# A change to a kernel

A Trainium2 kernel in raw Bass. Each change is traced through the code before it is run; then its result is given, and at the end why.

## The inputs

From the reference program:

~~~python
kernel_name = 'mk_decoder_postln_d1_seqx_r8_c2f9c2'
~~~

The reference program's inputs, by name, type and shape:

~~~text
x: float32 [4, 256, 128]
ctx_1024: float32 [4, 512, 128]
mask_1x1xSxS2_bk1: bool [1, 1, 256, 512]
L0_attn_Q: float32 [16, 64, 128]
L0_attn_K: float32 [16, 64, 128]
L0_attn_V: float32 [16, 64, 128]
L0_attn_O: float32 [128, 1024]
L0_xattn_Wq: float32 [128, 128]
L0_xattn_bq: float32 [128]
L0_xattn_Wk: float32 [128, 128]
L0_xattn_bk: float32 [128]
L0_xattn_Wv: float32 [128, 128]
L0_xattn_bv: float32 [128]
L0_xattn_Wo: float32 [128, 128]
L0_xattn_bo: float32 [128]
L0_ffn_norm_weight: float32 [128]
L0_ffn_gate_w: float32 [8, 128]
L0_ffn_w1: float32 [8, 256, 128]
L0_ffn_b1: float32 [8, 256]
L0_ffn_w2: float32 [8, 128, 256]
L0_ffn_b2: float32 [8, 128]
~~~

## The kernel

This version passes the check below. Parts that the changes do not touch are left out, as marked.

~~~python
from contextlib import ExitStack
import concourse.bass as bass
from concourse import mybir
F32 = mybir.dt.float32
BF16 = mybir.dt.bfloat16
U8 = mybir.dt.uint8
U32 = mybir.dt.uint32
I32 = mybir.dt.int32
ALU = mybir.AluOpType
ACT = mybir.ActivationFunctionType
AX = mybir.AxisListType
B, S, D = 4, 256, 128
SK = 512
H, DH = 16, 64
XH, XD = 16, 8
E, F = 8, 256
P = 128
QT = S // P
KT = SK // P
TILES = B * QT
# ... lines 21 to 25 left out
LN_EPS = 1e-5
# ... lines 27 to 51 left out
class Plan:
    def __init__(self, tiles):
        self.tiles, self.n, self.t0 = tiles, len(tiles), tiles[0]
# ... lines 55 to 57 left out
        self.k0, self.width = tiles[0] * P, self.n * P
# ... lines 59 to 64 left out
def build(nc, x, ctx_in, mask, aQ, aK, aV, aO, Wq, bq, Wk, bk, Wv, bv, Wo, bo, norm_w, gate_w,
          w1, b1, w2, b2, c_ident, c_causal, c_rope, c_fill, c_iota, out):
    with ExitStack() as top:
        def sb(name, shape, dt=F32, scope=top):
            return scope.enter_context(nc.sbuf_tensor(name, shape, dt))
        def sem(name):
            return top.enter_context(nc.semaphore(name))
        x_n = sb("x_n", [P, TILES, D])
# ... lines 73 to 75 left out
        b2_n = sb("b2_n", [E, D])
        neghalf = sb("neghalf", [P, TILES])
        iota = sb("iota", [P, E])
        big = sb("big", [P, 2 * H * D])
        ps = [top.enter_context(nc.psum_tensor(f"ps{i}", [P, 512], F32)) for i in range(2)]
        ps2 = [top.enter_context(nc.psum_tensor(f"pd{i}", [P, 1024], F32)) for i in range(2)]
# ... lines 82 to 89 left out
        with ExitStack() as att:
            identb = sb("identb", [P, P], BF16, att)
            early_open = sb("early_open", [1, 1], I32, att)
            xw_T = sb("xw_T", [P, 4, D], scope=att)
            xws_T = sb("xws_T", [P, 2, D], scope=att)
            cols_s = sb("cols_s", [P, 2], scope=att)
            bv_bc = sb("bv_bc", [P, D], scope=att)
            bo_bc = sb("bo_bc", [P, D], scope=att)
# ... lines 98 to 101 left out
            x1b = sb("x1b", [P, TILES, D], scope=att)
            x1c = sb("x1c", [P, QT, D], scope=att)
            x1_T = sb("x1_T", [P, S], scope=att)
            z_T = sb("z_T", [P, 8, S], scope=att)
            o_T = sb("o_T", [P, 8, D], scope=att)
            rot = sb("rot", [P, 2, SK], scope=att)
            q_parts = sb("q_parts", [P, PARTS, S], BF16, att)
            res = sb("res", [P, QT, D], scope=att)
            stats = sb("stats", [P, QT, 6], scope=att)
            mv = sb("mv", [P, QT, 2], scope=att)
            rstd = sb("rstd", [P, QT], scope=att)
# ... lines 113 to 117 left out
def out_proj(nc, bank, z_T, o_T, q):
    for j in range(8):
        last = nc.tensor.matmul(bank[:, q * D:(q + 1) * D], z_T[:, j, q * P:(q + 1) * P], o_T[:, j, :],
                                start=(j == 0), stop=(j == 7))
    return last
def moments(nc, ch, res, stats, mv, ready, passed):
    for q in range(QT):
        ch.link(nc.vector.bn_stats(stats[:, q, :], res[:, q, :]), passed=passed)
        last = nc.vector.bn_aggr(mv[:, q, :], stats[:, q, :])
    last.then_inc(ready, 1)
def normalise(nc, res, mv, rstd, dst, ready):
    for q in range(QT):
        last = nc.vector.tensor_scalar(dst[:, q, :], res[:, q, :], mv[:, q, 0:1], rstd[:, q:q + 1],
                                       ALU.subtract, ALU.mult)
    last.then_inc(ready, 1)
def both(row):
    return row.rearrange("p (a d) -> p a d", a=1).broadcast_to((P, QT, D))
# ... lines 135 to 139 left out
def q_round(eng, g, b, value, stored, loaded):
    q_parts, q_parts_d, q_op = g["q_parts"], g["q_parts_d"], g["q_op"]
    eng.dma_start(q_parts_d[b].rearrange("h d a k -> (h d) (a k)"),
                  q_parts[:, :, :].rearrange("p a k -> p (a k)")).then_inc(stored, 16)
    eng.wait_ge(stored, value)
# ... lines 145 to 148 left out
def row_scores_unit(nc, pe, g, plan, b, i, done):
    ps, q_op, k_op, identb, maskb = (g[k] for k in ("ps", "q_op", "k_op", "identb", "maskb"))
    h0, q = i // QT * plan.heads, i % QT
    for hh in range(plan.heads):
        dst = ps[i % 2][:, hh * plan.width:(hh + 1) * plan.width]
        ks = slice(plan.k0, plan.k0 + plan.width)
        nc.tensor.matmul(dst, identb[:, :], maskb[:, q, ks], start=True, stop=False)
        last = nc.tensor.matmul(dst, q_op[0:SROWS, h0 + hh, b * S + q * P:b * S + (q + 1) * P],
                                k_op[0:SROWS, b, h0 + hh, ks], start=False, stop=True)
# ... lines 158 to 163 left out
def self_block(nc, g):
# ... lines 165 to 169 left out
    (x_n, x1b, x1c, x1_T, ident, identb, xw_T, xws_T, cols, cols_s, bv_bc, bo_bc, b2_n, rope, maskb, mask_T, v_aug,
     neghalf, iota, ps, ps2, psx, k_parts_d, q_parts_d, k_op, q_op, z_T, o_T, rot, q_parts, big, ops_loaded, res,
     stats, mv, rstd) = (
        g[k] for k in ("x_n", "x1b", "x1c", "x1_T", "ident", "identb", "xw_T", "xws_T", "cols", "cols_s", "bv_bc",
                       "bo_bc", "b2_n", "rope", "maskb", "mask_T", "v_aug", "neghalf", "iota", "ps", "ps2", "psx",
                       "k_parts_d", "q_parts_d", "k_op", "q_op", "z_T", "o_T", "rot", "q_parts", "big",
                       "ops_loaded", "res", "stats", "mv", "rstd"))
    early_open, row_scores, row_max = g["early_open"], g["row_scores"], g["row_max"]
    with ExitStack() as st:
        def sb(name, shape, dt=F32):
            return st.enter_context(nc.sbuf_tensor(name, shape, dt))
        def sem(name):
            return g["top"].enter_context(nc.semaphore(name))
        qk_T = big[:, 0:H * D].rearrange("p (h d) -> p h d", h=H)
        v_n = big[:, H * D:2 * H * D].rearrange("p (t f) -> p t f", t=QT)
# ... lines 185 to 194 left out
        ctx_n = sb("ctx_n", [P, KT, D])
        ctx_T = sb("ctx_T", [P, SK])
        k_parts = sb("k_parts", [P, PARTS, SK], BF16)
        rows = sb("rows", [27, D])
        rows_s = sb("rows_s", [2, D])
# ... lines 200 to 205 left out
        xw_raw = prob_T[:, 0:4, 0:D]
# ... lines 207 to 222 left out
        dve_chain = sem("dve_chain"); dve_ln = sem("dve_ln"); dve_q = sem("dve_q"); pool_chain = sem("pool_chain")
# ... lines 224 to 278 left out
        psS = [ps2[0][:, 0:512], ps2[0][:, 512:1024], ps2[1][:, 0:512], ps2[1][:, 512:1024]]
# ... lines 280 to 284 left out
        def _(sp):
            half = lambda w, n: w[n * H // 2:(n + 1) * H // 2].rearrange("(j two) h m -> (two h) j m", two=2)
            xv = x.rearrange("b (t p) m -> p (b t) m", p=P)
            for n in range(2):
                sp.dma_start(q_raw[:, 4 * n:4 * n + 4, :], half(aQ, n)).then_inc(ld_qk[n], 16)
# ... lines 290 to 294 left out
            for n, w in enumerate((Wq, Wk, Wv, Wo)):
# ... lines 296 to 301 left out
            sp.dma_start(bv_bc[:, :], one(bv).broadcast_to((P, D))).then_inc(ld_bc, 16)
            sp.dma_start(bo_bc[:, :], one(bo).broadcast_to((P, D))).then_inc(ld_bc, 16)
            sp.dma_start(iota[:, :], c_iota.broadcast_to((P, E))).then_inc(ld_bc, 16)
# ... lines 305 to 309 left out
            def body(pl, plan):
# ... lines 311 to 313 left out
                ks = slice(plan.k0, plan.k0 + plan.width)
# ... lines 315 to 330 left out
            def program(plan):
                body(Place(0, True, False), plan)
                with sp.Fori(0, B - 2) as i:
# ... lines 334 to 337 left out
        def _(pool):
            pool.memset(neghalf[:, :], -0.5).then_inc(consts_ready, 1)
            pool.memset(v_aug[:, :, :, :, XD:XD + 1], 1.0).then_inc(consts_ready, 1)
            def body(pl):
                b = pl.b
                for h in range(H):
                    s = h % 4
                    pool.wait_ge(rinv_ready, b * H + h + 1)
                    nc.gpsimd.tensor_tensor(prob[:, s, 0:P], prob[:, s, 0:P],
                                            rinv[:, s, 0:1].broadcast_to((P, P)), ALU.mult)
                    nc.gpsimd.tensor_tensor(prob[:, s, P:3 * P], prob[:, s, P:3 * P],
                                            rinv[:, s, 1:2].broadcast_to((P, S)), ALU.mult).then_inc(prob_ready, 1)
                    if h == 8 and not pl.first:
                        ch = Steps(pool, pool_chain, b - 1, 1)
                        wait_alone(pool, passed, var_ready, b)
                        ch.link(nc.gpsimd.tensor_scalar(rstd[:, :], mv[:, :, 1], LN_EPS, None, ALU.add))
                        nc.gpsimd.tensor_tensor(rstd[:, :], rstd[:, :], neghalf[:, 0:QT],
                                                ALU.pow).then_inc(rstd_ready, 1)
                        ch.done()
            body(Place(0, True, False))
            with pool.Fori(0, B - 2) as i:
# ... lines 359 to 361 left out
        def _(act):
            half = lambda w, n: w[n * H // 2:(n + 1) * H // 2].rearrange("(j two) h m -> (two h) j m", two=2)
            for n in range(2):
                act.dma_start(k_raw[:, 4 * n:4 * n + 4, :], half(aK, n)).then_inc(ld_qk[n], 16)
            act.dma_start(ident[:, :], c_ident).then_inc(ld_id, 16)
            one = lambda v: v.rearrange("(a n) -> a n", a=1)
            for r0, n, v in ((0, 1, one(bq)), (1, 1, one(bk)), (2, 1, one(norm_w)), (3, E, gate_w),
                             (11, 2 * E, b1.rearrange("e (t p) -> (e t) p", p=P))):
# ... lines 370 to 427 left out
            def program(plan):
                for t in range(H):
                    step(Place(0, True, False), plan, t)
                with act.Fori(0, B - 2) as i:
# ... lines 432 to 437 left out
        def _(pe):
# ... lines 439 to 473 left out
            def item(pl, plan, name):
# ... lines 475 to 484 left out
                elif name == "ctx":
                    pe.wait_ge(ld_ctx, (b + 1) * 16)
                    for c, kt in enumerate(plan.tiles):
# ... lines 488 to 528 left out
                else:
                    pe.wait_ge(proj_act, pl.emptied("xt"))
                    for n, w in enumerate((xw_T[:, 0, :], xws_T[:, 0, :])):
                        last = nc.tensor.matmul(bank[:, n * S:(n + 1) * S], w, x1_T[:, :], start=True, stop=True)
                    last.then_inc(proj_ready, 1)
            def score_four(pl, h):
# ... lines 535 to 543 left out
                for g2 in range(2):
                    j = (h // 2 + g2) % 4
                    two = [(psS[2 * g2 + i], slice(DH * i, DH * (i + 1))) for i in range(2)]
# ... lines 547 to 562 left out
            def pv_four(pl, h):
# ... lines 564 to 570 left out
                for h2 in (h, h + 2):
                    pe.wait_ge(prob_T_copied, b * H + h2 + 2 + 2)
                    z = psZ[:, (h2 - h) * P:(h2 - h) * P + S]
                    two = [(h2 + i, slice(DH * i, DH * (i + 1))) for i in range(2)]
# ... lines 575 to 603 left out
            def program(plan):
                for t in range(H):
                    step(Place(0, True, False), plan, t)
                with pe.Fori(0, B - 2) as i:
# ... lines 608 to 613 left out
        def _(dve):
# ... lines 615 to 622 left out
            nc.vector.tensor_scalar(maskb[:, :, :], mask_raw[:, :, :], NEG_MASK, None, ALU.mult).then_inc(maskb_ready, 1)
# ... lines 624 to 646 left out
            def mask_scores(b, h):
# ... lines 648 to 650 left out
                nc.vector.tensor_tensor_reduce(prob[:, s, 0:P], psS[h % 4][:, 0:P], causal[:, P:2 * P], -1.0,
                                               3.0e38, ALU.add, ALU.min, nmax[:, s, 0:1])
                nc.vector.tensor_tensor_reduce(prob[:, s, P:3 * P], psS[h % 4][:, P:3 * P], causal[:, :], -1.0,
                                               3.0e38, ALU.add, ALU.min, nmax[:, s, 1:2]).then_inc(masked, 1)
# ... lines 655 to 658 left out
            def item(pl, plan, name, ch, chl, chq):
# ... lines 660 to 680 left out
                elif name in ("k0", "k1"):
# ... lines 682 to 688 left out
                    nc.vector.scalar_tensor_tensor(rot[:, n, 0:width], bank[:, 0:width], bias,
                                                   rope[:, n, plan.k0:plan.k0 + width], ALU.add,
                                                   ALU.mult).then_inc(proj_dve, 1)
                    if n == 1:
                        dve.wait_ge(proj_dve, pl.emptied("k1"))
                        r0, r1 = rot[:, 0, 0:width], rot[:, 1, 0:width]
                        ch.link(nc.vector.tensor_tensor(r0, r0, r1, ALU.add))
# ... lines 696 to 701 left out
                elif name == "cv":
                    heads = lambda v, t: v.rearrange("p (t h d) -> p t h d", t=t, h=XH)
                    nc.vector.tensor_tensor(v_aug[:, b, plan.t0:, :, 0:XD].rearrange("p t h d -> p t h d"),
                                            heads(bank[:, 0:width], plan.n),
                                            heads(bv_bc[:, :], 1).broadcast_to((P, plan.n, XH, XD)),
                                            ALU.add).then_inc(proj_dve, 1)
                elif name in ("o0", "o1"):
                    q = int(name[1])
                    nc.vector.tensor_tensor(res[:, q, :], bank[:, q * D:(q + 1) * D],
                                            x_n[:, bass.ds(2 * b - 2 + q, 1), :].rearrange("p a d -> p (a d)"),
                                            ALU.add).then_inc(proj_dve, 1)
                    if q == 1:
                        dve.wait_ge(proj_dve, pl.emptied("o1"))
                        moments(nc, chl, res, stats, mv, var_ready, passed)
                elif name == "q":
                    for n, bias in enumerate((cols, cols_s)):
                        last = nc.vector.scalar_tensor_tensor(rot[:, n, 0:S], bank[:, n * S:(n + 1) * S], bias[:, 0:1],
                                                              rope[:, n, 0:S], ALU.add, ALU.mult)
                    last.then_inc(proj_dve, 1)
            def body(pl, plan):
                b = pl.b
                ch = Steps(dve, dve_chain, b, 4)
                chl = Steps(dve, dve_ln, b - 1, 2)
                chq = Steps(dve, dve_q, b - 1, 4)
                for t in range(H + 4 if pl.last else H):
                    if t < H and t % 4 == 0:
                        mask_scores(b, t)
                    if t <= H and (t >= 1 or not pl.first):
                        invert(b, t - 1)
                    if t < H and t % 4 != 3:
                        mask_scores(b, t + 1)
                    if pl.last:
                        for rb, i in row_units(plan, t):
                            dve.wait_ge(row_scores, rb * plan.rows + i + 1)
                            row_max_unit(nc, g, plan, rb, i, row_max)
                    if t == 10 and not pl.first:
                        dve.wait_ge(rstd_ready, b)
                        normalise(nc, res, mv, rstd, x1c, x1_ready)
                        dve.wait_ge(x1_ready, b)
                        nc.vector.tensor_tensor(x1b[:, bass.ds(2 * b - 2, 2), :], x1c[:, :, :], both(bo_bc[:, :]),
                                                ALU.add)
                    if t == (13 if pl.last else 15) and not pl.first:
                        dve.wait_ge(proj_dve, pl.emptied("q"))
                        chq.link(nc.vector.tensor_tensor(rot[:, 0, 0:S], rot[:, 0, 0:S], rot[:, 1, 0:S], ALU.add))
                        dve.wait_ge(qparts_stored, (b - 1) * 16 + 1)
                        split_queries(nc, chq, rot, q_parts, qparts_ready)
                    if t == 15 and not pl.last:
                        dve.wait_ge(proj_ready, pl.made("v3"))
                        copy_xb(b + 1)
                    for name in pl.items(t):
                        if by(name) == "dve":
                            item(pl, plan, name, ch, chl, chq)
                ch.done()
                if not pl.first:
                    chl.done()
                    chq.done()
            take_y(0, 1, ps[0])
            take_y(1, 2, ps[1])
            copy_xb(0)
            take_y(2, 3, ps[0])
            take_y(3, 4, ps[1])
            def program(plan):
                body(Place(0, True, False), plan)
                with dve.Fori(0, B - 2) as i:
                    body(Place(i + 1, False, False), plan)
                body(Place(B - 1, False, True), plan)
            for_either(dve, early_open, program)
def mixture(nc, g, st, sem, c):
    passed = g["passed"]
    (x2_n, ident, cols, b2_n, neghalf, iota, ps, ps2, psx, out) = (
        g[k] for k in ("x2_n", "ident", "cols", "b2_n", "neghalf", "iota", "ps", "ps2", "psx", "out"))
    (t_n, t_T, w1_T, w2_T, w1_cur, old, t_copied, w_copied, w1c_ready, out_taken, z_copied, z_normed,
     x2c_copied) = (
        c[k] for k in ("t_n", "t_T", "w1_T", "w2_T", "w1_cur", "old", "t_copied", "w_copied", "w1c_ready",
                       "out_taken", "z_copied", "z_normed", "x2c_copied"))
    GATE_COL, B1_COL = 3, 11
    HALF = TOK // 2
    def sb(name, shape, dt=F32):
        return st.enter_context(nc.sbuf_tensor(name, shape, dt))
    logits = sb("logits", [P, TILES, E])
    top8 = sb("top8", [P, TILES, 8])
    idx8 = sb("idx8", [P, TILES, 8], U32)
    idx = sb("idx", [P, TILES, 2])
    gap = sb("gap", [P, TILES])
    tgap = sb("tgap", [P, TILES])
    wts = sb("wts", [P, 2, TILES])
    comb = sb("comb", [P, TILES, E])
    comb2 = sb("comb2", [P, TILES, E])
    hid = old[1].rearrange("p (s t n) -> p s t n", s=2, t=2)
    acc = old[2][:, 0:TILES * D].rearrange("p (t d) -> p t d", d=D)
    fin = old[2][:, TILES * D:2 * TILES * D].rearrange("p (t d) -> p t d", d=D)
    comb_T = old[3][0:E, 0:TOK]
    gate_T = old[3][0:E, TOK:2 * TOK]
    stats = sb("statsm", [P, TILES, 6])
    mv = sb("mvm", [P, TILES, 2])
    rstd = sb("rstdm", [P, TILES])
    gates = sem("gates"); gates_T = sem("gates_T"); gates_copied = sem("gates_copied"); gap_ready = sem("gap_ready")
    tgap_ready = sem("tgap_ready"); comb_ready = sem("comb_ready"); comb_turned = sem("comb_turned")
    comb_copied = sem("comb_copied"); bias_ready = sem("bias_ready")
    hid_ready = sem("hid_ready"); gelu_done = sem("gelu_done"); o_ready = sem("o_ready")
    o_added = sem("o_added"); varm_ready = sem("varm_ready"); rstdm_ready = sem("rstdm_ready")
    fin_ready = sem("fin_ready"); stored = sem("stored"); chain = sem("dvem_chain")
# ... lines 804 to 818 stand in the diff
            nc.gpsimd.tensor_copy(w1_cur[:, slot, :, :], w1_T[:, bass.ds(2 * e, 2), :]).then_inc(w1c_ready, 1)
# ... lines 820 to 831 stand in the diff
            nc.scalar.activation(w1_cur[:, e, :, :], w1_T[:, 2 * e:2 * e + 2, :], ACT.Copy).then_inc(w1c_ready, 1)
        act.sem_inc(gelu_done, 4)
        def take_gates(hf):
            act.wait_ge(gates_T, hf + 1)
            nc.scalar.activation(gate_T[:, hf * HALF:(hf + 1) * HALF], ps2[0][0:E, hf * HALF:(hf + 1) * HALF],
                                 ACT.Copy).then_inc(gates_copied, 1)
        def gelu(e, slot, units=range(4)):
            for u in units:
                hf, t = u // 2, u % 2
                act.wait_ge(o_ready, e * 2 + 2)
                wait_alone(act, passed, hid_ready, e * 4 + 8 + u + 1)
                nc.scalar.activation(hid[:, slot, t, hf * HALF:(hf + 1) * HALF], psH[u][:, :], ACT.Gelu,
                                     bias=cols[:, bass.ds(B1_COL + 2 * e + t, 1)]).then_inc(gelu_done, 1)
        for hf in range(2):
            take_gates(hf)
            gelu(0, 0, range(2 * hf, 2 * hf + 2))
        gelu(1, 1, range(2))
        act.wait_ge(gap_ready, 1)
        nc.scalar.activation(tgap[:, :], gap[:, :], ACT.Tanh, scale=0.5).then_inc(tgap_ready, 1)
        gelu(1, 1, range(2, 4))
        for hf in range(2):
            act.wait_ge(comb_turned, hf + 1)
            nc.scalar.activation(comb_T[:, hf * HALF:(hf + 1) * HALF], ps2[hf][0:E, 512:1024],
                                 ACT.Copy).then_inc(comb_copied, 1)
        with act.Fori(1, E // 2) as i:
            gelu(2 * i, 0)
            gelu(2 * i + 1, 1)
    def tensor(pe, turn_tokens):
        pe.sem_inc(hid_ready, 8)
        pe.sem_inc(o_ready, 4)
        def gates_of(hf):
            nc.tensor.matmul(ps2[0][0:E, hf * HALF:(hf + 1) * HALF], cols[:, GATE_COL:GATE_COL + E],
                             t_T[:, hf * HALF:(hf + 1) * HALF], start=True, stop=True).then_inc(gates_T, 1)
        def hidden(e, slot, units=range(4)):
            pe.wait_ge(w1c_ready, e + 1)
            for u in units:
                hf, t = u // 2, u % 2
                pe.wait_ge(gelu_done, e * 4 + u + 1)
                nc.tensor.matmul(psH[u][:, :], w1_cur[:, slot, t, :], t_T[:, hf * HALF:(hf + 1) * HALF],
                                 start=True, stop=True).then_inc(hid_ready, 1)
        def outputs(e, slot, rnd, halves=range(2)):
            pe.wait_ge(gelu_done, e * 4 + 4 + 4)
            for hf in halves:
                pe.wait_ge(o_added, rnd * 2 + hf + 1)
                for c in range(4):
                    for t in range(2):
                        last = nc.tensor.matmul(psO[hf][:, c * D:(c + 1) * D],
                                                hid[:, slot, t, (4 * hf + c) * P:(4 * hf + c + 1) * P],
                                                w2_T[:, bass.ds(2 * e + t, 1), :].rearrange("p a d -> p (a d)"),
                                                start=(t == 0), stop=(t == 1))
                last.then_inc(o_ready, 1)
        pe.wait_ge(w_copied, E)
        pe.wait_ge(t_copied, B - 1 + 1)
        pe.wait_ge(out_taken, B + 2)
        pe.wait_ge(z_copied, 4 * B + 1)
        pe.wait_ge(z_normed, 4 * B + 1)
        gates_of(0)
        hidden(0, 0, range(2))
        turn_tokens(B - 1, ps2[1][:, 512:1024])
        pe.wait_ge(t_copied, B + 1)
        gates_of(1)
        hidden(0, 0, range(2, 4))
        pe.wait_ge(gates_copied, 2)
        for t in range(TILES):
            last = nc.tensor.transpose(ps2[0][:, t * E:(t + 1) * E], gate_T[:, t * P:(t + 1) * P], ident[0:E, 0:E])
        last.then_inc(gates, 1)
        hidden(1, 1)
        outputs(0, 0, 0, range(1))
        pe.wait_ge(comb_ready, 1)
        for hf in range(2):
            for c in range(4):
                last = nc.tensor.transpose(ps2[hf][0:E, 512 + c * P:512 + (c + 1) * P], comb[:, 4 * hf + c, :],
                                           ident[:, :])
            last.then_inc(comb_turned, 1)
        outputs(0, 0, 0, range(1, 2))
        for hf in range(2):
            pe.wait_ge(comb_copied, hf + 1)
            pe.wait_ge(o_added, 2 + hf + 1)
            for c in range(4):
# ... lines 911 to 922 stand in the diff
        mean_squares(B - 1)
        scale_tokens(B - 1)
        take_tokens(B - 1, ps2[1][:, 512:1024])
        dve.wait_ge(gates, 1)
        ch.link(nc.vector.tensor_copy(logits[:, :, :], ps2[0][:, 0:TILES * E].rearrange("p (t e) -> p t e", t=TILES)))
        for t in range(TILES):
            last = nc.vector.max(top8[:, t, :], logits[:, t, :])
        ch.link(last)
        for t in range(TILES):
            last = nc.vector.max_index(idx8[:, t, :], top8[:, t, :], logits[:, t, :])
        ch.link(last)
        nc.vector.tensor_tensor(gap[:, :], top8[:, :, 1], top8[:, :, 0], ALU.subtract).then_inc(gap_ready, 1)
        ch.link(nc.vector.tensor_copy(idx[:, :, :], idx8[:, :, 0:2]))
        dve.wait_ge(x2c_copied, B + 1)
        for hf in range(2):
            nc.vector.tensor_scalar(acc[:, 4 * hf:4 * hf + 4, :], x2_n[:, 4 * hf:4 * hf + 4, :], 2.0, None,
                                    ALU.mult).then_inc(o_added, 1)
        dve.wait_ge(tgap_ready, 1)
        nc.vector.tensor_scalar(wts[:, 0, :], tgap[:, :], -0.5, 0.5, ALU.mult, ALU.add)
        ch.link(nc.vector.tensor_scalar(wts[:, 1, :], tgap[:, :], 0.5, 0.5, ALU.mult, ALU.add))
        bc = lambda v: v.rearrange("p (t a) -> p t a", a=1).broadcast_to((P, TILES, E))
        experts = iota[:, :].rearrange("p (a e) -> p a e", a=1).broadcast_to((P, TILES, E))
        nc.vector.tensor_tensor(comb[:, :, :], experts, bc(idx[:, :, 0]), ALU.is_equal)
        ch.link(nc.vector.tensor_tensor(comb2[:, :, :], experts, bc(idx[:, :, 1]), ALU.is_equal))
        nc.vector.tensor_tensor(comb[:, :, :], comb[:, :, :], bc(wts[:, 0, :]), ALU.mult)
        ch.link(nc.vector.tensor_tensor(comb2[:, :, :], comb2[:, :, :], bc(wts[:, 1, :]), ALU.mult))
        nc.vector.tensor_tensor(comb[:, :, :], comb[:, :, :], comb2[:, :, :], ALU.add).then_inc(comb_ready, 1)
        ch.done()
        def add(e, hf, rnd):
            dve.wait_ge(o_ready, e * 2 + 4 + hf + 1)
            dve.wait_ge(o_added, rnd * 2 + hf + 1)
            for c in range(4):
                t = 4 * hf + c
                last = nc.vector.scalar_tensor_tensor(acc[:, t, :], psO[hf][:, c * D:(c + 1) * D],
                                                      comb[:, t, bass.ds(e, 1)], acc[:, t, :], ALU.mult, ALU.add)
            last.then_inc(o_added, 1)
        dve.wait_ge(comb_ready, 1)
        for hf in range(2):
            add(0, hf, 0)
        for hf in range(2):
            dve.wait_ge(bias_ready, hf + 1)
# ... lines 964 to 985 stand in the diff
    moe.sync, moe.gpsimd, moe.scalar, moe.tensor, moe.vector = sync, gpsimd, scalar, tensor, vector
    return moe
def cross_and_moe_block(nc, g):
    passed = g["passed"]
    (x_n, x1b, x1c, x1_T, x2_n, ident, identb, xw_T, xws_T, cols, cols_s, bo_bc, rope, maskb, mask_T, v_aug, neghalf,
     ps, ps2, psx, k_op, q_op, z_Ts, o_T, rot, q_parts, big, res, stats, mv, rstd, ops_loaded, w_loaded,
     early_open, nmax, row_scores, row_max) = (
        g[k] for k in ("x_n", "x1b", "x1c", "x1_T", "x2_n", "ident", "identb", "xw_T", "xws_T", "cols", "cols_s",
                       "bo_bc", "rope", "maskb", "mask_T", "v_aug", "neghalf", "ps", "ps2", "psx", "k_op", "q_op",
                       "z_T", "o_T", "rot", "q_parts", "big", "res", "stats", "mv", "rstd", "ops_loaded",
                       "w_loaded", "early_open", "nmax", "row_scores", "row_max"))
    with ExitStack() as st:
        def sb(name, shape, dt=F32):
            return st.enter_context(nc.sbuf_tensor(name, shape, dt))
        def sem(name):
            return g["top"].enter_context(nc.semaphore(name))
        nrest = sb("nrest", [P, QT, XH])
        m_parts = sb("m_parts", [P, QT, PARTS, XH], BF16)
        m_T = sb("m_T", [PARTS * XH, S], BF16)
        v_cur = sb("v_cur", [P, KT, XH, XD + 1])
        prob = sb("probx", [P, 4, 4 * S])
        z_aug = sb("z_aug", [P, 2, S])
        rsum = sb("rsumx", [P, QT, 4])
        z_n = sb("z_n", [P, QT, XH, XD])
        z_T = sb("z_Tx", [P, S])
        mid = sb("mid", [P, QT, D])
        x2c = sb("x2c", [P, QT, D])
        ms = sb("ms", [P, QT])
        rms = sb("rms", [P, QT])
        t_n = sb("t_n", [P, QT, D])
        t_T = sb("t_T", [P, TOK])
        old = [k_op[:, b, :, :].rearrange("p h k -> p (h k)").bitcast(F32) for b in range(B)]
        w1_T = old[0][:, 0:E * F].rearrange("p (n f) -> p n f", f=P)
        w2_T = old[0][:, E * F:2 * E * F].rearrange("p (n d) -> p n d", d=D)
        w1_cur = sb("w1_cur", [P, 2, 2, P])
        o_made = sem("o_made"); o_out = sem("o_out"); var3_ready = sem("var3_ready"); rstd3_ready = sem("rstd3_ready")
        x13_ready = sem("x13_ready"); x1t_ready = sem("x1t_ready"); x1t_copied = sem("x1t_copied")
        q_proj = sem("q_proj"); qparts3_ready = sem("qparts3_ready"); q3_stored = sem("q3_stored")
        q3_loaded = sem("q3_loaded"); x1b_ready = sem("x1b_ready"); tail_chain = sem("tail_chain")
        pool_tail = sem("pool_tail"); psum_zeroed = sem("psum_zeroed")
        q3_out = sem("q3_out")
        x2c_copied = sem("x2c_copied"); ms_ready = sem("ms_ready"); rms_ready = sem("rms_ready")
        t_ready = sem("t_ready"); t_turned = sem("t_turned"); t_copied = sem("t_copied"); pool_rms = sem("pool_rms")
        w_turned = sem("w_turned"); w_copied = sem("w_copied"); w1c_ready = sem("w1c_ready")
        mparts_ready = sem("mparts_ready")
        shift_turned = sem("shift_turned"); shift_copied = sem("shift_copied"); shift_loaded = sem("shift_loaded")
        v_ready = sem("v_ready"); col_scores = sem("col_scores"); probs = sem("probs"); pv_done = sem("pv_done")
        z_copied = sem("zx_copied"); z_turned = sem("z_turned"); z_normed = sem("z_normed")
        norm_chain = sem("norm_chain"); zn_turned = sem("zn_turned"); zn_copied = sem("zn_copied")
        out_ready = sem("out_ready"); out_taken = sem("out_taken"); var_ready = sem("varx_ready")
        x2_done = sem("x2_done"); ln_chain = sem("ln_chain"); pool_chain = sem("poolx_chain"); pool_ln = sem("pool_ln")
        ALL_OPS = 16 * (OPS_FIXED + B * OPS_K + (B - 1) * OPS_Q)
        w1_raw = big[:, 0:E * F].rearrange("p (n d) -> p n d", d=D)
        w2_raw = big[:, E * F:2 * E * F].rearrange("p (e f) -> p e f", e=E)
        NORM_COL = 2
        ROWS_BEFORE_NORM = 1
        psW = [ps2[0][:, 0:512], ps2[0][:, 512:1024], ps2[1][:, 0:512], ps2[1][:, 512:1024]]
        psz = psx[1][:, 0:S]
        psm = ps[1][:, 0:S]
        def bodies(eng, body):
            body(0, True, True, False)
            body(1, False, True, False)
            with eng.Fori(2, B) as b:
                body(b, False, False, False)
            body(B, False, False, True)
        def due(step, n, first, last):
            gr = step // n - 1
            return gr if step % n == 0 and (gr >= 0 or not first) and (gr < 0 or not last) else None
        moe = mixture(nc, g, st, sem, locals())
        block = st.enter_context(nc.Block())
        @block.sync
        def _(sp):
            sp.sem_inc(shift_loaded, 1)
            def shift(b):
                sp.wait_ge(shift_copied, b + 1)
                sp.dma_start(q_op[SROWS:TROWS, :, bass.ds(b * S, S)], m_T[:, :]).then_inc(shift_loaded, 16)
            for b in range(ROW_LEAD):
                shift(b)
            sp.wait_ge(qparts3_ready, 1)
            q_round(sp, g, B - 1, 16, q3_stored, q3_loaded)
            for n in range(2):
                es = slice(n * E // 2, (n + 1) * E // 2)
                sp.dma_start(w1_raw[:, n * E:(n + 1) * E, :],
                             g["w1"][es].rearrange("e (t p) d -> p (e t) d", p=P)).then_inc(w_loaded[n], 16)
                sp.dma_start(w2_raw[:, es, :], g["w2"][es].rearrange("e d f -> d e f")).then_inc(w_loaded[n], 16)
            with sp.Fori(ROW_LEAD, B) as b:
# ... lines 1072 to 1075 left out
        def _(pool):
            pool.sem_inc(x2_done, 1)
            def program(plan):
                def shift_parts(b):
                    ch = Steps(pool, pool_chain, b, 4)
# ... lines 1081 to 1089 left out
                def layer_norm(b):
                    ch = Steps(pool, pool_ln, b, 3)
                    wait_alone(pool, passed, var_ready, b + 1)
                    ch.link(nc.gpsimd.tensor_scalar(rstd[:, :], mv[:, :, 1], LN_EPS, None, ALU.add))
                    ch.link(nc.gpsimd.tensor_tensor(rstd[:, :], rstd[:, :], neghalf[:, 0:QT], ALU.pow))
                    wide = lambda v: v.rearrange("p (q a) -> p q a", a=1).broadcast_to((P, QT, D))
                    ch.link(nc.gpsimd.tensor_tensor(mid[:, :, :], res[:, :, :], wide(mv[:, :, 0]), ALU.subtract))
                    pool.wait_ge(t_ready, b + 1)
                    pool.wait_ge(x2c_copied, b + 1)
                    nc.gpsimd.tensor_tensor(x2c[:, :, :], mid[:, :, :], wide(rstd[:, :]), ALU.mult).then_inc(x2_done, 1)
# ... lines 1100 to 1102 left out
                    ch.link(nc.gpsimd.tensor_scalar(rms[:, :], ms[:, :], RMS_EPS, None, ALU.add))
                    nc.gpsimd.tensor_tensor(rms[:, :], rms[:, :], neghalf[:, 0:QT], ALU.pow).then_inc(rms_ready, 1)
# ... lines 1105 to 1108 left out
                nc.gpsimd.tensor_scalar(rstd[:, :], mv[:, :, 1], LN_EPS, None, ALU.add).then_inc(pool_tail, 1)
                pool.wait_ge(pool_tail, 1)
                nc.gpsimd.tensor_tensor(rstd[:, :], rstd[:, :], neghalf[:, 0:QT], ALU.pow).then_inc(rstd3_ready, 1)
                for b in range(ROW_LEAD, B):
                    shift_parts(b)
                with pool.Fori(0, B) as b:
# ... lines 1115 to 1118 left out
        def _(act):
            act.sem_inc(probs, 2)
            act.sem_inc(z_copied, 1)
            def take_w(n):
                act.wait_ge(w_turned, n + 1)
                dst = (w1_T, w2_T)[n % 2]
# ... lines 1125 to 1132 left out
            def program(plan):
                n, units = plan.n, plan.units
                def exps(b, u):
                    act.wait_ge(col_scores, b * units + u + 1)
                    act.wait_ge(pv_done, b * units + u + 1)
                    nc.scalar.activation(prob[:, u % 4, :], ps2[u % 2][:, :], ACT.Exp).then_inc(probs, 1)
# ... lines 1139 to 1143 left out
                def body(b, first, rows, last):
                    for u in range(OUT_STEP + 1 if last else units):
# ... lines 1146 to 1150 left out
                        if u == 1 and not last:
                            act.wait_ge(pv_done, b * units + 4)
                            nc.scalar.activation(v_cur[:, plan.tiles[0]:, :, :].rearrange("p t h d -> p (t h d)"),
                                                 v_aug[:, b, plan.tiles[0]:, :, :].rearrange("p t h d -> p (t h d)"),
# ... lines 1155 to 1169 left out
        def _(pe):
# ... lines 1171 to 1179 left out
            def tail_queries():
                pe.wait_ge(x1t_copied, 1)
                for n, w in enumerate((xw_T[:, 0, :], xws_T[:, 0, :])):
# ... lines 1183 to 1205 left out
            def program(plan):
# ... lines 1207 to 1210 left out
                def col_unit(b, u):
                    gr, kt = u // n, plan.tiles[u % n]
                    pe.wait_ge(probs, b * units + u + 1)
                    for hh in range(4):
                        dst = ps2[u % 2][:, hh * S:(hh + 1) * S]
# ... lines 1216 to 1219 left out
                def pv_unit(b, u):
                    gr, kt = u // n, plan.tiles[u % n]
# ... lines 1222 to 1301 left out
        def _(dve):
            dve.wait_ge(o_made, 2)
            nc.vector.tensor_tensor(res[:, :, :], psx[0][:, 0:S].rearrange("p (q d) -> p q d", q=QT),
                                    x_n[:, 2 * B - 2:2 * B, :], ALU.add).then_inc(o_out, 1)
            dve.wait_ge(o_out, 1)
            moments(nc, Steps(dve, tail_chain, 0, 2), res, stats, mv, var3_ready, passed)
# ... lines 1308 to 1313 left out
            def mean_squares(bb):
                dve.wait_ge(x2_done, bb + 1 + 1)
                nc.vector.tensor_copy(x2_n[:, bass.ds(2 * bb, 2), :], x2c[:, :, :]).then_inc(x2c_copied, 1)
                for q in range(QT):
                    last = nc.vector.tensor_tensor_reduce(t_n[:, q, :], x2c[:, q, :], x2c[:, q, :], 1.0 / D, 0.0, ALU.mult,
                                                          ALU.add, ms[:, q:q + 1])
                last.then_inc(ms_ready, 1)
            def scale_tokens(bb):
                dve.wait_ge(rms_ready, bb + 1)
                for q in range(QT):
                    last = nc.vector.tensor_scalar(t_n[:, q, :], x2c[:, q, :], rms[:, q:q + 1], None, ALU.mult)
                last.then_inc(t_ready, 1)
            def take_tokens(bb, bank):
                dve.wait_ge(t_turned, bb + 1)
                nc.vector.tensor_scalar(t_T[:, bass.ds(bb * S, S)], bank[:, 0:S], cols[:, NORM_COL:NORM_COL + 1], None,
                                        ALU.mult).then_inc(t_copied, 1)
            def tail_norm():
                dve.wait_ge(rstd3_ready, 1)
                normalise(nc, res, mv, rstd, x1c, x13_ready)
                dve.wait_ge(x13_ready, 1)
                nc.vector.tensor_tensor(x1b[:, 2 * B - 2:2 * B, :], x1c[:, :, :], both(bo_bc[:, :]),
                                        ALU.add).then_inc(x1b_ready, 1)
            def tail_queries():
                ch = Steps(dve, tail_chain, 0, 4, base=2)
                dve.wait_ge(q_proj, 2)
                for n, bias in enumerate((cols, cols_s)):
                    last = nc.vector.scalar_tensor_tensor(rot[:, n, 0:S], psx[1][:, n * S:(n + 1) * S], bias[:, 0:1],
                                                          rope[:, n, 0:S], ALU.add, ALU.mult)
# ... lines 1342 to 1344 left out
                ch.link(nc.vector.tensor_tensor(rot[:, 0, 0:S], rot[:, 0, 0:S], rot[:, 1, 0:S], ALU.add))
                split_queries(nc, ch, rot, q_parts, qparts3_ready)
                ch.done()
            def program(plan):
# ... lines 1349 to 1352 left out
                def norm_z(b, gr):
# ... lines 1354 to 1360 left out
                    nc.vector.tensor_tensor(z_n[:, :, h0:h0 + 4, :], z[:, :, :, 0:XD],
                                            rsum[:, :, :].rearrange("p q (h a) -> p q h a", a=1).broadcast_to((P, QT, 4, XD)),
                                            ALU.mult).then_inc(z_normed, 1)
                def body(b, first, rows, last_body):
                    for u in range(OUT_STEP + 1 if last_body else units):
# ... lines 1366 to 1382 left out
                        if u == OUT_STEP and not first:
# ... lines 1384 to 1387 left out
                            nc.vector.tensor_tensor(res[:, :, :], psm.rearrange("p (q d) -> p q d", q=QT),
                                                    x1b[:, bass.ds(2 * b - 2, 2), :], ALU.add).then_inc(out_taken, 1)
                            dve.wait_ge(out_taken, b + 2)
                            ch = Steps(dve, ln_chain, b - 1, 2)
                            moments(nc, ch, res, stats, mv, var_ready, passed)
# ... lines 1393 to 1401 left out
def _constants():
# ... lines 1403 to 1413 left out
    return {"ident": np.eye(P, dtype=np.float32), "causal": causal, "rope": rope, "fill": fill,
            "iota": np.arange(E, dtype=np.float32)[None, :]}
def kernel(**inputs):
# ... lines 1417 to 1431 left out
    args.append(nc.dram_tensor("out_0", (B, S, D), F32, kind="ExternalOutput").ap())
# ... lines 1433 to 1435 left out
~~~

## The check

Each version is built for the chip and then run in the instruction-level simulator with its race detector on. The run must end, and the outputs must be finite and agree with the reference within bounds. A version can fail by a data race, a semaphore race, a deadlock, NaN or inf, wrong values, a read of memory that it has not written, or a refusal by the build. The simulator fills memory that was never written with NaN and refuses most reads of bytes that still belong to an earlier tile.

## Change 1, to the kernel above

~~~diff
--- before.py
+++ after.py
@@ -804,15 +804,17 @@
     pool_chain = sem("poolm_chain")
     psH = [ps[0], ps[1], psx[0], psx[1]]
     psO = [ps2[0][:, 0:512], ps2[1][:, 0:512]]
+    psL = [ps2[0][:, 512:1024], ps2[1][:, 512:1024]]
+    PARTS_OUT = [slice(0, 4), slice(4, 6), slice(6, 8)]
     class Programs:
         pass
     moe = Programs()
     def sync(sp):
         ov = out.rearrange("b (t p) m -> p (b t) m", p=P)
-        for hf in range(2):
-            sp.wait_ge(fin_ready, hf + 1)
-            sp.dma_start(ov[:, 4 * hf:4 * hf + 4, :], fin[:, 4 * hf:4 * hf + 4, :]).then_inc(stored, 16)
-        sp.wait_ge(stored, 32)
+        for n, part in enumerate(PARTS_OUT):
+            sp.wait_ge(fin_ready, n + 1)
+            sp.dma_start(ov[:, part, :], fin[:, part, :]).then_inc(stored, 16)
+        sp.wait_ge(stored, 16 * len(PARTS_OUT))
     def gpsimd(pool):
         def copy_w1(e, slot):
             pool.wait_ge(hid_ready, e * 4 + 4)
@@ -820,12 +822,11 @@
         with pool.Fori(1, E // 2) as i:
             copy_w1(2 * i, 0)
             copy_w1(2 * i + 1, 1)
-        for hf in range(2):
-            half = slice(4 * hf, 4 * hf + 4)
-            pool.wait_ge(varm_ready, hf + 1)
-            nc.gpsimd.tensor_scalar(rstd[:, half], mv[:, half, 1], LN_EPS, None, ALU.add).then_inc(pool_chain, 1)
-            pool.wait_ge(pool_chain, hf + 1)
-            nc.gpsimd.tensor_tensor(rstd[:, half], rstd[:, half], neghalf[:, half], ALU.pow).then_inc(rstdm_ready, 1)
+        for n, part in enumerate(PARTS_OUT):
+            pool.wait_ge(varm_ready, n + 1)
+            nc.gpsimd.tensor_scalar(rstd[:, part], mv[:, part, 1], LN_EPS, None, ALU.add).then_inc(pool_chain, 1)
+            pool.wait_ge(pool_chain, n + 1)
+            nc.gpsimd.tensor_tensor(rstd[:, part], rstd[:, part], neghalf[:, part], ALU.pow).then_inc(rstdm_ready, 1)
     def scalar(act):
         for e in range(2):
             act.wait_ge(w_copied, 1)
@@ -911,12 +912,26 @@
                 last = nc.tensor.matmul(psO[hf][:, c * D:(c + 1) * D], comb_T[:, (4 * hf + c) * P:(4 * hf + c + 1) * P],
                                         b2_n[:, :], start=True, stop=True)
             last.then_inc(bias_ready, 1)
-        with pe.Fori(0, E // 2 - 1) as i:
+        with pe.Fori(0, E // 2 - 2) as i:
             hidden(2 * i + 2, 0)
             outputs(2 * i + 1, 1, 2 * i + 2)
             hidden(2 * i + 3, 1)
             outputs(2 * i + 2, 0, 2 * i + 3)
-        outputs(E - 1, 1, E)
+        hidden(E - 2, 0)
+        outputs(E - 3, 1, E - 2)
+        hidden(E - 1, 1)
+        def last_outputs(hf, cs):
+            pe.wait_ge(gelu_done, (E - 1) * 4 + 4 + 2 * hf + 2)
+            for c in cs:
+                for t in range(2):
+                    last = nc.tensor.matmul(psL[hf][:, c * D:(c + 1) * D], hid[:, 1, t, (4 * hf + c) * P:(4 * hf + c + 1) * P],
+                                            w2_T[:, 2 * E - 2 + t, :], start=(t == 0), stop=(t == 1))
+            last.then_inc(o_ready, 1)
+        outputs(E - 2, 0, E - 1, range(1))
+        last_outputs(0, range(4))
+        outputs(E - 2, 0, E - 1, range(1, 2))
+        last_outputs(1, range(2))
+        last_outputs(1, range(2, 4))
     def vector(dve, mean_squares, scale_tokens, take_tokens):
         LINKS = 7
         ch = Steps(dve, chain, 0, LINKS)
@@ -964,22 +979,38 @@
             dve.wait_ge(o_added, 2 + hf + 1)
             nc.vector.tensor_tensor(acc[:, 4 * hf:4 * hf + 4, :], psO[hf].rearrange("p (t d) -> p t d", t=4),
                                     acc[:, 4 * hf:4 * hf + 4, :], ALU.add).then_inc(o_added, 1)
-        with dve.Fori(1, E - 1) as e:
+        with dve.Fori(1, E - 2) as e:
             for hf in range(2):
                 add(e, hf, e + 1)
-        for hf in range(2):
-            add(E - 1, hf, E)
-            dve.wait_ge(o_added, 2 * (E + 1) + hf + 1)
-            for t in range(4 * hf, 4 * hf + 4):
+        MADE, ADDED = 2 * (E - 2) + 4, 2 * E
+        def add_part(nth, bank, e, tiles, earlier):
+            dve.wait_ge(o_ready, MADE + nth + 1)
+            dve.wait_ge(o_added, earlier)
+            for t in tiles:
+                last = nc.vector.scalar_tensor_tensor(acc[:, t, :], bank[:, t % 4 * D:(t % 4 + 1) * D], comb[:, t, e:e + 1],
+                                                      acc[:, t, :], ALU.mult, ALU.add)
+            last.then_inc(o_added, 1)
+        def part_moments(n, nth):
+            dve.wait_ge(o_added, ADDED + nth + 1)
+            tiles = range(PARTS_OUT[n].start, PARTS_OUT[n].stop)
+            for t in tiles:
                 last = nc.vector.bn_stats(stats[:, t, :], acc[:, t, :])
             last.then_inc(chain, 1)
-            dve.wait_ge(chain, LINKS + hf + 1)
-            for t in range(4 * hf, 4 * hf + 4):
+            dve.wait_ge(chain, LINKS + n + 1)
+            for t in tiles:
                 last = nc.vector.bn_aggr(mv[:, t, :], stats[:, t, :])
             last.then_inc(varm_ready, 1)
-        for hf in range(2):
-            dve.wait_ge(rstdm_ready, hf + 1)
-            for t in range(4 * hf, 4 * hf + 4):
+        add_part(0, psO[0], E - 2, range(0, 4), ADDED - 1)
+        add_part(1, psL[0], E - 1, range(0, 4), ADDED + 1)
+        part_moments(0, 1)
+        add_part(2, psO[1], E - 2, range(4, 8), ADDED)
+        add_part(3, psL[1], E - 1, range(4, 6), ADDED + 3)
+        part_moments(1, 3)
+        add_part(4, psL[1], E - 1, range(6, 8), ADDED + 3)
+        part_moments(2, 4)
+        for n, part in enumerate(PARTS_OUT):
+            dve.wait_ge(rstdm_ready, n + 1)
+            for t in range(part.start, part.stop):
                 last = nc.vector.tensor_scalar(fin[:, t, :], acc[:, t, :], mv[:, t, 0:1], rstd[:, t:t + 1],
                                                ALU.subtract, ALU.mult)
             last.then_inc(fin_ready, 1)
~~~

### Trace

1. The diff, hunk by hunk.
 - Setup and sync: adds `psL` (second halves of `ps2[0]` and `ps2[1]`) and `PARTS_OUT` (tiles 0-3, 4-5, 6-7). Three output DMAs replace two; `fin_ready` and `stored` change.
 - Pool: rstd is computed in three parts, touching `varm_ready`, `pool_chain`, `rstdm_ready`.
 - PE: the Fori runs 2 trips instead of 3. Experts 6 and 7 are peeled, and expert 7 writes `psL` through `last_outputs` (`gelu_done`, `o_ready`).
 - DVE: the Fori stops before expert 6. `add_part` and `part_moments` replace the tail (`o_ready`, `o_added`, `chain`, `varm_ready`), and normalising runs in three parts.

2. PE loop coverage. The old `Fori(0, 3)` made hidden 2..7 and outputs 1..6. The new `Fori(0, 2)` makes hidden 2..5 and outputs 1..4. The peeled lines then give `hidden(6)`, `outputs(5, 1, 6)`, `hidden(7)`, outputs of 6 by halves, and expert 7. Every expert appears once, and slot equals e mod 2 throughout. Round is e+1, so 6 for expert 5 and 7 for expert 6 are right.

3. Can the peeled part deadlock?
 - `hidden(6)` waits for `gelu_done` 25..28. The semaphore starts at 4 and gains 4 per expert, so expert 5 gives 25..28.
 - `hidden(7)` waits for 29..32, which expert 6 gives.
 - Gelu of 7 waits for `o_ready` 7*2+2 = 16. That is 4 initial plus 12 from outputs 0..5, and `outputs(5,...)` is issued before `hidden(7)`.
 - Gelu of 6 needs 14, met by outputs(4).
 - `copy_w1(7)` waits for `hid_ready` 32 = 8 + 24, reached after `hidden(5)`.

 No cycle arises.

4. `last_outputs` waits for 28+4+2*hf+2 = 34 and 36. Expert 7's units bring the count to 33, 34, 35, 36; units 0 and 1 belong to half 0, and 2 and 3 to half 1. Operand `w2_T[:, 2 * E - 2 + t, :]` is row 14+t = 2*7+t. The `hid` slot is 1. Both are the right data and are ready.

5. `o_ready` at the tail. `MADE` = 2*6+4 = 16, the value after outputs(5). PE then issues 17 (expert 6 half 0), 18 (expert 7 half 0), 19 (expert 6 half 1), 20 (expert 7 tiles 4-5), 21 (tiles 6-7). The DVE calls with nth 0..4 use `psO[0]`, `psL[0]`, `psO[1]`, `psL[1]`, `psL[1]` in the same order. Only PE increments it, and the Trainium skill's TensorE page says MATMULs complete in program order.

6. `o_added`. Acc setup leaves 2, add(0) 4, bias 6, and add(1) through add(5) leave 16 = `ADDED`.
 - PE's `outputs(6)` waits for 15 and 16, after add(5) has read each `psO` bank.
 - `add_part(0)` waits for 15 and makes 17. `add_part(1)` waits for 17 and makes 18. `part_moments(0, 1)` waits for 18.
 - `add_part(2)` waits for 16 and makes 19. `add_part(3)` waits for 19 and makes 20. Moments wait for 20.
 - `add_part(4)` waits for 19 and makes 21. Moments wait for 21.

 Each accumulate of a tile follows the previous write of that tile.

7. `chain`. The printed links before it are logits, max, max_index, idx, wts, comb2 compare, comb2 multiply: seven, matching `LINKS`. `part_moments` waits for 8, 9, 10. Pool's three passes wait for `varm_ready` 1..3 and its own `pool_chain` 1..3. The `neghalf[:, part]` slices lie inside 8 columns. `fin_ready` goes 1..3, and the last sync wait is 48 = 3*16, which only all three DMAs can reach.

8. Is `psL` free when expert 7 arrives? Its earlier users in the mixture are the gates half 1 in `ps2[0][0:E, 512:1024]` (freed by `gates_copied` 2), the token turn in `ps2[1][:, 512:1024]` (freed by `t_copied` B+1), and the comb transposes in `ps2[hf][0:E, 512:...]` (freed by `comb_copied`, waited for by PE before the bias). Nothing printed uses these halves afterwards. Each half is 512 fp32 = one 2 KiB bank, so a write to `psL[0]` beside a read of `psO[0]` stays in another bank.

9. What happens inside `psL[1]`? PE issues
`last_outputs(1, range(2))`
`last_outputs(1, range(2, 4))`.
The first writes columns 0:256 and makes `o_ready` 20. The second's only wait is `gelu_done` 36, already met by the first, so it writes columns 256:512 of the same bank straight away. DVE's `add_part(3, psL[1], E - 1, range(4, 6), ADDED + 3)` waits for `o_ready` 20, not 21, and reads columns 0:256 of that bank. No PE wait names `o_added` 20 before the second call, and no DVE wait names 21 before that read.

10. Does using different columns make this harmless? The bytes are disjoint, but the Trainium skill's PSUM page says a TensorE write and a VectorE access to the same bank × quadrant at once raise `PSUM_COLLISION`, disjoint columns included, and that guarding must be by bank. All 128 partitions are used, so every quadrant is shared.

11. Does timing separate them? After count 17, PE has 20 matmuls before 20 and four more afterwards. DVE has two four-tile adds, four `bn_stats`, four `bn_aggr` and another four-tile add before `add_part(3)`. Those lengths are comparable, so DVE may arrive in the window of the last four matmuls, or later. Nothing orders the two. In contrast, the old tail finished a whole bank before its `o_ready` increment and waited on `o_added` before reusing it.

12. Start flags: the second call's `start=True` clears the written bits of the bank after tiles 4-5 are finished groups. The page says only bits are cleared, not data, so the sums for tiles 4-5 survive. Values as such stay right.

13. Weighing. Counts, coverage, operands and deadlock all close. The remaining fault is the unordered PE write and DVE read in the one bank `psL[1]`, a PSUM bank conflict. The doubt is whether overlap is judged by bank and whether the schedule exposes it. The forecast is a data race, with a pass as the main alternative.

Verdict before the run: it fails with a data race (chance of passing: 30 in 100).

### Result

The version failed with a data race.

~~~text
PsumBankConflict: PSUM bank conflict (core 0): DVE READ(pd1) and the earlier PE WRITE(pd1) both use PSUM bank 5, partitions 0-31, and nothing orders them: the earlier instruction is PE instruction #1473 and engine DVE is only synchronized with PE instructions through #1469.
Prior Instruction I-8722 :  PE Matmult out=[dt.float32@pd1_set+896:[[1024, 128], [1, 128]]] in=[dt.float32@k_op_set+3968:[[16384, 128], [1, 128]], dt.float32@k_op_set+8064:[[16384, 128], [1, 128]]] start_tensor_calc=False stop_tensor_calc=True tile_size=(128, 128) tile_position=(0, 0)  update:S[o_ready]++1
Current Instruction I-9553 : DVE TensorScalarPtr wait:S[o_added]>=19 out=[dt.float32@k_op_set+8704:[[16384, 128], [1, 128]]] in=[dt.float32@pd1_set+512:[[1024, 128], [1, 128]], dt.float32@comb_set+39:[[64, 128], [1, 1]], dt.float32@k_op_set+8704:[[16384, 128], [1, 128]]] op0=AluOpType.mult reverse0=False op1=AluOpType.add reverse1=False apply_transpose=False is_tensor_scalar_addr=False is_scalar_tensor_tensor=True is_tensor_tensor_scan=False negate_second_output=False 
~~~

## Trying a fix

Step 9 found it. `pd1_set+896` is the second call's column block c=3, PE #1473; `pd1_set+512` is tile 4, read by DVE after `o_added` 19 and `o_ready` 20, synchronized only through #1469. Tiles 6-7 need another bank; waiting for 21 would lose the split.

~~~diff
--- before.py
+++ after.py
@@ -921,16 +921,16 @@
         outputs(E - 3, 1, E - 2)
         hidden(E - 1, 1)
-        def last_outputs(hf, cs):
+        def last_outputs(bank, hf, cs):
             pe.wait_ge(gelu_done, (E - 1) * 4 + 4 + 2 * hf + 2)
             for c in cs:
                 for t in range(2):
-                    last = nc.tensor.matmul(psL[hf][:, c * D:(c + 1) * D], hid[:, 1, t, (4 * hf + c) * P:(4 * hf + c + 1) * P],
+                    last = nc.tensor.matmul(bank[:, c * D:(c + 1) * D], hid[:, 1, t, (4 * hf + c) * P:(4 * hf + c + 1) * P],
                                             w2_T[:, 2 * E - 2 + t, :], start=(t == 0), stop=(t == 1))
             last.then_inc(o_ready, 1)
         outputs(E - 2, 0, E - 1, range(1))
-        last_outputs(0, range(4))
+        last_outputs(psL[0], 0, range(4))
         outputs(E - 2, 0, E - 1, range(1, 2))
-        last_outputs(1, range(2))
-        last_outputs(1, range(2, 4))
+        last_outputs(psL[1], 1, range(2))
+        last_outputs(psH[0], 1, range(2, 4))
     def vector(dve, mean_squares, scale_tokens, take_tokens):
         LINKS = 7
@@ -1007,5 +1007,5 @@
         add_part(3, psL[1], E - 1, range(4, 6), ADDED + 3)
         part_moments(1, 3)
-        add_part(4, psL[1], E - 1, range(6, 8), ADDED + 3)
+        add_part(4, psH[0], E - 1, range(6, 8), ADDED + 3)
         part_moments(2, 4)
         for n, part in enumerate(PARTS_OUT):
~~~

Tiles 6-7 go to `psH[0]`, whose last reader is expert 7's first Gelu, `gelu_done` 33; PE already waits for 36. DVE reads that bank only after `o_ready` 21, and `psL[1]` gets no write after 20. No count, wait or allocation changes, and no printed line uses `ps[0]` later. The remaining risk is a fault further down the new tail, which the run had not reached; its counts close in steps 6 and 7, so a pass is likely. Chance of passing: 92 in 100.

The patched version passed the check.

The pass confirms that moving the tiles 6-7 sums to `psH[0]` removes the conflict, and that the tail behind it, which the first run had not reached, has no further fault that the check finds; the patched version was not run on a chip. The patch cures the fault. It adds no wait and gives up nothing of the change: the three-part split stays. Another bank was one cure and not the only one: a PE wait for `o_added` 20 before the second `last_outputs(1, ...)` call would also order the read of tiles 4-5 before the write, and would keep the three parts.

## Why change 1 failed

The rule is in the Trainium skill's PSUM page and in the message: engines are kept apart by bank × quadrant, disjoint columns included. The earlier tail was protected because one increment followed a whole bank's matmuls and PE waited for `o_added` before it wrote that bank again. A chip would be harmed when the accesses overlap: the page reports a collision error and wrong read data even at disjoint columns. No run shows how often they would overlap.

The trace in hindsight. Steps 9 and 10 decided it, and both hold. The recounts of steps 4 to 7 hold as well, as do the 20 matmuls of step 11. The result settles both doubts in step 13: the check judges by bank, and the missing order alone is enough, so the timing weighed in step 11 was not needed. Step 12's data argument covers the `start` flags only. No step rested on left-out lines for the fault. The trace named no second fault, and the patched version passed without showing one.

To carry over. When a change splits the matmuls into one PSUM bank so that a reader can start after the first part, check that the reader's wait covers the last write to that bank, that the later write waits until the reader has finished with the first part, or that the later part goes to another bank whose earlier accesses by other engines are ordered before it; disjoint columns in one bank and quadrant do not separate two engines.
